# A change to a kernel

A Trainium2 kernel in raw Bass for eight cores. Each change is traced through the code before it is run; then its result is given, and at the end why.

## The inputs

The reference program's inputs, by name, type and shape, before any split over the cores:

~~~text
x: float32 [8, 224, 512]
ctx_1024: float32 [8, 750, 512]
L0_attn_Wq: float32 [512, 512]
L0_attn_Wkv_short: float32 [512, 1024]
L0_attn_Wkv_long: float32 [512, 1024]
L0_attn_Wo: float32 [512, 512]
L0_attn_mix_weight: float32 []
L0_attn_decay_factor: float32 []
L0_xattn_Wq: float32 [512, 512]
L0_xattn_Wkv: float32 [1024, 512]
L0_xattn_Wo: float32 [512, 512]
L0_ffn_router_w: float32 [512, 4]
L0_ffn_router_b: float32 [4]
L0_ffn_wq: float32 [4, 512, 512]
L0_ffn_bq: float32 [4, 512]
L0_ffn_wk: float32 [4, 512, 512]
L0_ffn_bk: float32 [4, 512]
L0_ffn_wv: float32 [4, 512, 512]
L0_ffn_bv: float32 [4, 512]
L0_ffn_wo: float32 [4, 512, 512]
L0_ffn_bo: float32 [4, 512]
~~~

## The kernel

This version passes the check below. Parts that the changes do not touch are left out, as marked.

~~~python
from contextlib import ExitStack
import concourse.bass as bass
from concourse import mybir
ALU = mybir.AluOpType
ACT = mybir.ActivationFunctionType
AX = mybir.AxisListType
F32 = mybir.dt.float32
F32R = mybir.dt.float32r
CORES, L, D, H, E, C = 8, 224, 512, 16, 4, 750
HD = D // H
T = L // 2
QT = L // T
KC = D // 128
M = KC
# ... lines 15 to 41 left out
def wait_read(eng, ring, job):
    eng.wait_ge(ring.freed(job), ring.at[job] // NA + 1)
# ... lines 44 to 73 left out
    for job in jobs:
# ... lines 75 to 77 left out
        for j, job in enumerate(jobs):
# ... lines 79 to 91 left out
def pe_channels(pe, ring, job, j, w, xnt, tiles=range(2)):
# ... lines 93 to 115 left out
    job = (p * R + r) * (M // 2) + j
# ... lines 117 to 162 left out
def pe_output(pe, ring, job, q, w, o):
    take_bank(pe, ring, job)
    pe_products(pe, ring.bank(job)[0:T, :],
                [([part[:, r, q * T:(q + 1) * T] for part in o], [part[:, r, :] for part in w])
                 for r in range(R)]).then_inc(ring.ready, 1)
# ... lines 168 to 183 left out
def dve_norm_rows(dve, normed, chain, c, q):
    veps, root, inv, rstd = (t[:, q:q + 1] for t in (c.veps, c.root, c.inv, c.rstd))
    c.normalised += 1
    chain.link(dve.bn_stats(c.stats[:, q, :], c.x_sb[:, q, :]))
    chain.link(dve.bn_aggr(c.mean_var[:, q, :], c.stats[:, q, :]))
    dve.tensor_scalar(veps, c.mean_var[:, q, 1:2], EPS, None, ALU.add).then_inc(c.root_in, 1)
    dve.wait_ge(c.root_out, c.normalised)
    chain.link(dve.reciprocal(inv, root))
    chain.link(dve.tensor_tensor(rstd, inv, inv, ALU.mult))
    chain.link(dve.tensor_tensor(rstd, rstd, veps, ALU.mult))
    chain.link(dve.tensor_scalar(rstd, rstd, -0.5, 1.5, ALU.mult, ALU.add))
    chain.link(dve.tensor_tensor(rstd, rstd, inv, ALU.mult))
    dve.tensor_scalar(c.xn[:, q, :], c.x_sb[:, q, :], c.mean_var[:, q, 0:1], rstd, ALU.subtract, ALU.mult
                      ).then_inc(normed, 1)
def dve_maxima(dve, g, st, n, p, r, j, neg_max):
    job = (p * R + r) * (M // 2) + j
# ... lines 200 to 207 left out
def dve_residual(dve, normed, chain, ring, stage, c):
    for q in range(QT):
        job = f"{stage}.out{q}"
        wait_done(dve, ring, job)
        dve.tensor_tensor(c.x_sb[:, q, :], c.x_sb[:, q, :], ring.bank(job)[0:T, :], ALU.add
# ... lines 213 to 215 left out
def dve_norm_groups(dve, g, chain, pv, recip, weighted, o_sb, factors, ahead_of):
    o_chain = Chain(dve, g.o_ready)
    for p in range(g.passes):
        for r in range(R):
# ... lines 220 to 225 left out
            dve.scalar_tensor_tensor(out=weighted[:] if p else o, in0=recip[:], scalar=factors[p],
                                     in1=bank[:, 0:L], op0=ALU.mult, op1=ALU.mult).then_inc(g.pv_free, 1)
            dve.wait_ge(g.pv_free, 3 + group)
            if p:
                o_chain.link(dve.tensor_tensor(o, o, weighted[:], ALU.add))
def dve_norm_split(dve, g, n, chain, o_chain, pv, recip, weighted, o_split, ahead_of):
    for r in range(R):
# ... lines 233 to 236 left out
        for span in spans:
            high, low = o_split[:, 0, r, span], o_split[:, 1, r, span]
            chain.link(dve.reciprocal(recip[:, span], bank[:, L:2 * L][:, span]))
            dve.tensor_tensor(high, recip[:, span], bank[:, span], ALU.mult)
            product = dve.tensor_tensor(weighted[:, span], recip[:, span], bank[:, span], ALU.mult)
# ... lines 242 to 246 left out
            o_chain.link(dve.tensor_tensor(low, weighted[:, span], high.bitcast(F32), ALU.subtract))
# ... lines 248 to 253 left out
def load_stack(eng, ready, r, stack, high, low, high_blocks, low_block):
    src = slice(HD * r, HD * (r + 1))
    for block in high_blocks:
        eng.dma_start(stack[HD * block:HD * (block + 1), r, :, :].bitcast(F32), high[src, :, :].bitcast(F32)
                      ).then_inc(ready, DMA)
    eng.dma_start(stack[HD * low_block:HD * (low_block + 1), r, :, :].bitcast(F32), low[src, :, :].bitcast(F32)
# ... lines 260 to 271 left out
class Common:
    def __init__(self, nc, ctx):
        def sb(name, shape, dt=F32):
            return ctx.enter_context(nc.sbuf_tensor(name, shape, dt))
# ... lines 276 to 279 left out
        self.x_sb = sb("x_sb", [T, QT, D])
# ... lines 281 to 289 left out
        self.router_w, self.router_bias = sb("router_w", [128, KC, E]), sb("router_bias", [T, E])
# ... lines 291 to 295 left out
        self.value_bias = sb("value_bias", [128, E, M])
# ... lines 297 to 301 left out
def attentions(nc, c, x_in, a_weights, mix, decay, dist_in, ident_in, ctx_in, x_weights, cos_in, sin_in, rot_in,
               e_weights, router_w, router_b, value_bias):
    with ExitStack() as ctx:
        def sb(name, shape, dt=F32, scope=ctx):
            return scope.enter_context(nc.sbuf_tensor(name, shape, dt))
# ... lines 307 to 314 left out
        at_join, at_norm = ["x.v0"], ["x.v1"]
        queries_x = ["x.q0", "x.q1"]
        at_stack, along_x = ["x.v2", "x.v3"], ["x.v4", "x.v5"]
        order = (["a.xnt0", "a.xnt1"] + split_a + values_a + along_scores + at_turn
                 + [job for jobs in along_tiles.values() for job in jobs] + at_join + ["a.out0", "a.out1"] + at_norm
                 + ["x.xnt0", "x.xnt1"] + queries_x + ["x.rq0", "x.rq1"] + at_stack
                 + along_x[:1] + ["x.max0"] + along_x[1:] + [f"x.max{r}" for r in range(1, R)] + ["x.out0", "x.out1"])
        turned = [job for job in order if job[:3] in ("x.r",) or job[2] == "r"]
        context_keys, turned_queries = ([job for job in turned if job[3] == what] for what in "kq")
        ring = BankRing(c.bank, order, new_sem, "ax")
# ... lines 325 to 371 left out
        with ExitStack() as early_scope:
            w_halves = [[sb(f"a_w_{half}{i}", [128, KC, D], F32R, early_scope) for half in ("high", "low")]
                        for i in range(2)]
            xnt_parts = [sb(f"a_xnt_{half}", [128, KC, L], F32R, early_scope) for half in ("high", "low")]
# ... lines 376 to 378 left out
        with ExitStack() as self_scope:
            w_values = {name: sb(f"a_w_{name}", [128, KC, D], F32, self_scope) for name in ("vs", "vl")}
            high = {name: sb(f"a_{name}_high", [128, M, L], F32R, self_scope) for name in names_a}
            low = {name: sb(f"a_{name}_low", [128, M, L], F32R, self_scope) for name in names_a}
# ... lines 383 to 422 left out
        x_order = [("job", k) for k in range(group_jobs + 2)] + [("turn", 0)]
        x_order += [("job", k) for k in range(group_jobs + 2, 2 * group_jobs)]
        first_mixed, mixed_tiles = 2 * group_jobs, (R - 2) * group_tiles
        for i in range(R * group_tiles):
            x_order.append(("tile", i))
            left = jobs_x - first_mixed
            jobs = [("job", first_mixed + k) for k in range(i * left // mixed_tiles, (i + 1) * left // mixed_tiles)
                    if i < mixed_tiles]
            pair = [("pair", i // 2 - 2)] * (i >= 4 and i % 2 == 0)
            x_order += jobs[:-1] + pair + [("values", i - 1)] * (i > 0) + jobs[-1:]
            r, t = divmod(i, group_tiles)
            if r < R - 1 and t == (0 if r == 0 else 1):
                x_order.append(("turn", r + 1))
        x_order += [("pair", R * group_tiles // 2 - 2), ("values", R * group_tiles - 1)]
# ... lines 437 to 442 left out
        with nc.Block() as block:
            @block.sync
            def _(sp):
                def load(to, source, sem):
                    sp.dma_start(to, source).then_inc(sem, DMA)
                for q in range(QT):
                    load(c.x_sb[:, q, :], x_in[q], x_loaded[q])
# ... lines 450 to 468 left out
                for r in range(R):
                    load_stack(sp, a.stack_ready[r], r, q_stack, high["q"], low["q"], *Q_BLOCKS)
                    load_stack(sp, a.stack_ready[r], r, k_stacks[0], high["ks"], low["ks"], *K_BLOCKS)
# ... lines 472 to 501 left out
            def _(pool):
# ... lines 503 to 508 left out
                for r in range(R):
                    load_stack(pool, long_ready[r], r, k_stacks[1], high["kl"], low["kl"], *K_BLOCKS)
                pool.wait_ge(tables_loaded, 3 * DMA)
                def cosines(job):
                    raw, _, cos_j, _, _ = rotated(job)
                    wait_done(pool, ring, job)
                    pool.tensor_tensor(raw, raw, cos_j, ALU.mult).then_inc(cos_ready, 1)
# ... lines 516 to 533 left out
                for k in range(x_pairs):
# ... lines 535 to 537 left out
                    pool.tensor_tensor(pair_space[k % len(pair_space)][0:CK], p_x[2 * k % x.slots][0:CK],
                                       p_x[(2 * k + 1) % x.slots][0:CK], ALU.add).then_inc(pair_added, 1)
            @block.scalar
            def _(act):
                act.sem_inc(a.exp_done, NST)
                def evacuate(job):
# ... lines 544 to 549 left out
                    if stage == "a" and what in names_a:
                        if what == "ks":
                            act.wait_ge(bias_ready, 1)
                        act.activation(high[what][:, 2 * j:2 * j + 2, :].rearrange("p c n -> p (c n)"),
# ... lines 554 to 629 left out
            def _(dve):
                chain = Chain(dve, a.dve_chain)
                dve.sem_inc(a.pv_free, 1)
                def sin_half(job):
# ... lines 634 to 638 left out
                    dve.tensor_tensor(blocks(sin_part[:, j % 2, 0:size], job), blocks(ring.bank(job)[:, 0:size], job),
                                      sin_j, ALU.mult).then_inc(ring.freed(job), 1)
                def rotate(job):
# ... lines 642 to 645 left out
                    dve.tensor_tensor(raw, raw, blocks(sin_part[:, j % 2, 0:size], job), ALU.add).then_inc(summed, 1)
# ... lines 647 to 655 left out
                chain.link(dve.tensor_scalar(slope[:], knobs[:, 1:2], -1.0, 1.0, ALU.mult, ALU.add))
                chain.link(dve.tensor_scalar(slope[:], slope[:], -1.0 / a.scale, None, ALU.mult))
                chain.link(dve.tensor_copy(slope_high[:], slope[:]))
                chain.link(dve.tensor_scalar(is_flat[:], slope[:], 0.0, None, ALU.is_equal))
                dve.tensor_tensor(key_scale[:], slope_high[:].bitcast(F32), is_flat[:], ALU.add)
                chain.link(dve.tensor_tensor(slope[:], slope[:], is_flat[:], ALU.add))
                chain.link(dve.reciprocal(exp_scale[:], slope[:]))
                chain.link(dve.tensor_tensor(exp_scale[:], exp_scale[:], key_scale[:], ALU.mult))
                chain.link(dve.tensor_copy(key_scale[:], exp_scale[:]))
                chain.link(dve.reciprocal(exp_scale[:], key_scale[:]))
                dve.tensor_scalar(exp_scale[:], exp_scale[:], a.scale, None, ALU.mult).then_inc(bias_ready, 1)
# ... lines 667 to 669 left out
                dve.tensor_scalar(diagonal[:], c.ident[0:T, 0:T], slope_high[0:T, 0:1].bitcast(F32), None, ALU.mult
# ... lines 671 to 682 left out
                for i, job in enumerate(split_a):
                    name, part = job[2:-1], slice(2 * int(job[-1]), 2 * int(job[-1]) + 2)
                    dve.wait_ge(a.high_ready, i + 1)
                    dve.scalar_tensor_tensor(
                        out=low[name][:, part, :].rearrange("p c n -> p (c n)"), in0=ring.bank(job)[:, 0:2 * L],
                        scalar=key_scale[:, 0:1] if name == "ks" else 1.0,
                        in1=high[name][:, part, :].rearrange("p c n -> p (c n)").bitcast(F32),
                        op0=ALU.mult, op1=ALU.subtract).then_inc(ring.freed(job), 1)
# ... lines 691 to 700 left out
                chain.link(dve.tensor_scalar(alpha[:, 0:1], alpha[:, 0:1], 1.0, None, ALU.add))
                chain.link(dve.reciprocal(alpha[:, 0:1], alpha[:, 0:1]))
                chain.link(dve.tensor_scalar(alpha[:, 1:2], alpha[:, 0:1], -1.0, 1.0, ALU.mult, ALU.add))
# ... lines 704 to 736 left out
                def divide(group):
                    dve.wait_ge(x.o_ready, len(halves) * (group + 1))
                    dve.tensor_tensor(o_sb[:, group, :], recip[:], c.pv[group % NPV][:, 0:L], ALU.mult
                                      ).then_inc(x.pv_free, 1)
                halves = [slice(q * T, (q + 1) * T) for q in range(QT)]
                for what, i in x_order:
# ... lines 743 to 748 left out
                    elif what == "turn":
# ... lines 750 to 758 left out
                for q, half in enumerate(halves):
                    invert(R - 1, half)
                    dve.wait_ge(x.o_ready, len(halves) * (R - 1) + (q + 1))
                    dve.tensor_tensor(o_sb[:, R - 1, half], recip[:, half], c.pv[(R - 1) % NPV][:, half], ALU.mult
# ... lines 763 to 765 left out
            def _(pe):
# ... lines 767 to 774 left out
                def step(job, k):
                    j, bank = int(job[-1]), ring.bank(job)
                    if k == 0:
# ... lines 778 to 780 left out
                        if job == "x.v0":
# ... lines 782 to 786 left out
                    if job[2] == "r" and job[3] == "q":
# ... lines 788 to 790 left out
                        last = True
                    elif job[2] == "r":
                        mm = pe.matmul(bank[:, 0:HALF], rot[:], k_raw[:, j // 2, (j % 2) * HALF:(j % 2 + 1) * HALF],
                                       start=True, stop=True)
                        last = True
                    elif job[2] == "k":
                        m, part = j // 2, slice((j % 2) * HALF, (j % 2 + 1) * HALF)
                        m, part = j // 2, slice((j % 2) * (C - CHUNK), (j % 2) * (C - CHUNK) + CHUNK)
                        last = k == KC - 1
                        mm = context_products(bank[:, 0:CHUNK], k, *[
                            [half[:, k, m * 128:(m + 1) * 128] for half in (x_high["k"], x_low["k"])],
                            [half[:, k, part] for half in (ctx_high, ctx_low)]])
                    else:
                        last = k == KC - 1
                        mm = context_products(bank[0:CK, :], k, *[
                            [half[:, k, j * CK:(j + 1) * CK] for half in (ctx_high, ctx_low)],
                            [half[:, k, :] for half in (x_high["v"], x_low["v"])]])
                    if last:
# ... lines 809 to 848 left out
                for q in range(QT):
                    pe_output(pe, ring, f"a.out{q}", q, [a_w["out"]], [o_sb])
# ... lines 851 to 870 left out
                def turn(r):
                    pe.wait_ge(x.score_read, (r + 1) * group_jobs)
                    take_bank(pe, ring, f"x.max{r}")
                    for q in range(QT):
                        mm = pe.transpose(ring.bank(f"x.max{r}")[0:M, q * T:(q + 1) * T],
                                          c.neg_max[:, 0, q, M * r:M * (r + 1)], c.ident[0:T, 0:T])
                    mm.then_inc(ring.ready, 1)
                def score_tile(i):
                    r, t = divmod(i, group_tiles)
                    if t == 0:
                        pe.wait_ge(x.max_in_stack, DMA * (r + 1))
                    if i == 0:
                        pe.wait_ge(x.score_read, first_mixed - 1)
                    elif i <= mixed_tiles:
                        pe.wait_ge(x.exp_done, i)
                    elif i == mixed_tiles + 1:
                        pe.wait_ge(x.score_read, jobs_x)
                    else:
                        pe.wait_ge(x.exp_done, i - 1)
                    for m in range(M):
                        mm = pe.matmul(c.st[tile_slot(i)][0:CK, m // 2, (m % 2) * L:(m % 2 + 1) * L],
                                       k_stack[0:x.rows[0], r, m, t * CK:(t + 1) * CK], q_stack[0:x.rows[0], r, m, :],
                                       start=True, stop=True)
                    mm.then_inc(x.st_ready, 1)
                def value_tile(i):
                    r, t = divmod(i, group_tiles)
                    pe.wait_ge(x.exp_done, i + 1)
                    if t == 0 and r >= NPV:
                        pe.wait_ge(x.pv_free, r - 1)
                    pe_value_products(pe, x, c.pv[r % NPV], r, t, c.ones, v, p_x[i % x.slots], i // 2 >= x_pairs)
                def sum_pair(k):
                    pe.wait_ge(pair_added, k + 1)
                    r, t = divmod(2 * k + 1, group_tiles)
                    for m in range(M):
                        mm = pe.matmul(c.pv[r % NPV][HD * m:HD * (m + 1), L:2 * L], c.ones[0:CK, :],
                                       pair_space[k % len(pair_space)][0:CK, m, :], start=False,
                                       stop=(t == group_tiles - 1), skip_group_check=True)
                    mm.then_inc(pair_summed, 1)
                pe.wait_ge(x_rows_set, DMA)
                for what, i in x_order:
                    if what == "job":
                        score_job(i)
                    elif what == "turn":
                        turn(i)
                    elif what == "tile":
                        score_tile(i)
                    elif what == "pair":
                        sum_pair(i)
                    else:
                        value_tile(i)
                pe.wait_ge(x_w_loaded["out"], DMA)
                pe.wait_ge(x.pv_free, R - 1)
                for q in range(QT):
                    pe.wait_ge(last_divided, q + 1)
                    pe_output(pe, ring, f"x.out{q}", q, [x_w["out"]], [o_sb])
                for q in range(QT):
                    pe.wait_ge(c.normed, q + 1)
                    for k in range(KC):
                        pe.transpose(c.st[0][:, k // 2, (k % 2) * L + q * T:(k % 2) * L + (q + 1) * T],
                                     c.xn[:, q, k * 128:(k + 1) * 128], c.ident[0:T, 0:T])
def load_expert_weight(eng, c, weights, j):
    e, i = WEIGHT_ORDER[j]
    slot = j % RAWS
    to, sem = c.w[:, RAW_SLOTS[slot], :, :], c.raw_loaded[slot]
    if i != OUT_WEIGHT:
        eng.dma_start(to, weights[i][e, :, :, :]).then_inc(sem, DMA)
        return
    for r in range(R):
        eng.dma_start(to[HD * r:HD * (r + 1), :, :],
                      weights[i][e, :, r, :].rearrange("(m d) n -> d m n", m=M)).then_inc(sem, DMA)
def experts(nc, c, weights, bq_in, bk_in, bo_in, out):
    with ExitStack() as ctx:
        def sb(name, shape, dt=F32):
            return ctx.enter_context(nc.sbuf_tensor(f"e_{name}", shape, dt))
        def new_sem(name):
            return ctx.enter_context(nc.semaphore(f"e_{name}"))
        last = E - 1
        pairs = M // 2
        turns = QT * pairs
        slots = 3
        scale = 0.5
# ... lines 952 to 961 stand in the diff
            order += [job for jobs in beside_scores[e] + beside_tiles[e] for job in jobs]
        order += [f"{last}.out0", f"{last}.out1"]
        ring = BankRing(c.bank, order, new_sem, "ring")
        loaded, raw_ready = new_sem("biases_loaded"), new_sem("raw_ready")
        split_high, split = new_sem("split_high"), new_sem("split")
        logits_ready, logits_read = new_sem("logits_ready"), new_sem("logits_read")
        shifted_ready, probs_ready = new_sem("shifted_ready"), new_sem("probs_ready")
        constants_set, picks_set = new_sem("constants_set"), new_sem("picks_set")
        mask_ready, diagonal_ready, gate_ready = new_sem("mask_ready"), new_sem("diagonal_ready"), new_sem("gate_ready")
        mask_spread, mask_copied = new_sem("mask_spread"), new_sem("mask_copied")
        w_rounded, w_ready = new_sem("w_rounded"), new_sem("w_ready")
        qk_ready, bo_added, stored = new_sem("qk_ready"), new_sem("bo_added"), new_sem("stored")
        score_ready, score_read = new_sem("score_ready"), new_sem("score_read")
        max_turned, max_copied = new_sem("max_turned"), new_sem("max_copied")
        st_ready, exp_done, p_used = new_sem("st_ready"), new_sem("exp_done"), new_sem("p_used")
        o_ready, last_divided, last_ready = new_sem("o_ready"), new_sem("last_divided"), new_sem("last_ready")
        chained = new_sem("dve_chain")
        w_high, w_low = (sb(f"w_{half}", [128, 4, KC, D], F32R) for half in ("high", "low"))
        xnt = sb("xnt", [128, 2, KC, L], F32R)
        raw = sb("raw", [128, KC, L])
# ... lines 982 to 988 stand in the diff
        bias = {"q": sb("bq", [128, E, M]), "k": sb("bk", [128, E, M])}
        bv, bo = c.value_bias, sb("bo", [T, E, D])
        shifted, probs, gate, mask = (sb(name, [T, E, QT]) for name in ("shifted", "probs", "gate", "mask"))
        logits = sb("logits", [T, E, QT])
        top, above = (sb(name, [T, QT]) for name in ("top", "above"))
        def scratch(i, columns=E * QT):
            return c.st[1][0:T, 0, i * E * QT:i * E * QT + columns]
        logits_too, rank, spread_mask = (scratch(i).rearrange("p (e t) -> p e t", e=E) for i in range(3))
        total = scratch(3, QT)
        one = sb("one", [T, 128])
        ones_row, diagonals = sb("ones_row", [T, 128], F32R), sb("diagonals", [T, E, QT, T], F32R)
        mask_row = sb("mask_row", [128, E, L], F32R)
        pick32, picks = sb("pick32", [128, HD]), sb("picks", [128, M, T], F32R)
        def halves_of_banks(ap):
            return ap.rearrange("p (a b) n -> p a (b n)", a=2)
        def per_token(ap):
            return ap.rearrange("p e t -> p t e")
        def over_tokens(ap):
            return ap.unsqueeze(1).broadcast_to([T, E, QT])
        def rows_of(r):
            return slice(HD * r, HD * (r + 1))
        o_last = raw
        last_parts = [(m, slice(0, L)) for m in range(M - 1)] + [(M - 1, slice(q * T, (q + 1) * T)) for q in range(QT)]
        with nc.Block() as block:
            @block.sync
            def _(sp):
                sp.dma_start(bias["q"][:], bq_in).then_inc(loaded, DMA)
                sp.dma_start(bias["k"][:], bk_in).then_inc(loaded, DMA)
                sp.dma_start(bo[:], bo_in.partition_broadcast(T)).then_inc(loaded, DMA)
                for j in range(RAWS_EARLY, len(WEIGHT_ORDER)):
                    if j >= RAWS:
                        sp.wait_ge(w_ready, j - RAWS + 1)
                    load_expert_weight(sp, c, weights, j)
                for q in range(QT):
                    wait_read(sp, ring, f"{last}.out{q}")
                    sp.dma_start(out[q], c.x_sb[:, q, :]).then_inc(stored, DMA)
                sp.wait_ge(stored, QT * DMA)
            @block.gpsimd
            def _(pool):
                pool.memset(neg_max[:], 0.0).then_inc(constants_set, 1)
                pool.memset(one[:], 1.0).then_inc(constants_set, 1)
                for j, (e, i) in enumerate(WEIGHT_ORDER[:-1]):
                    pool.wait_ge(w_rounded, j + 1)
                    pool.tensor_tensor(w_low[:, i], c.w[:, RAW_SLOTS[j % RAWS], :, :], w_high[:, i].bitcast(F32),
                                       ALU.subtract).then_inc(w_ready, 1)
            @block.scalar
            def _(act):
                def round_weight(e, i):
                    j = WEIGHT_ORDER.index((e, i))
                    if e > 0:
                        wait_done(act, ring, f"{e - 1}." + ("q1", "k1", "v1", "out1")[i])
                    act.wait_ge(c.raw_loaded[j % RAWS], raw_landed(j))
                    act.copy(w_high[:, i], c.w[:, RAW_SLOTS[j % RAWS], :, :]).then_inc(w_rounded, 1)
                def channels(job):
                    e, name, j = int(job[0]), job[2], int(job[3])
                    wait_done(act, ring, job)
                    for a in range(2):
                        m = 2 * j + a
                        ins = act.activation(qk[name][:, e % 2, m, :], ring.bank(job)[:, a * L:(a + 1) * L],
                                             ACT.Identity, bias=bias[name][:, e, m:m + 1])
                        if a == 0:
                            ins.then_inc(qk_ready, 1)
                    ins.then_inc(ring.freed(job), 1)
                def values(e, q):
                    job = f"{e}.v{q}"
                    wait_done(act, ring, job)
                    act.copy(v[:, e % 2, q, :], ring.bank(job)[0:T, :]).then_inc(ring.freed(job), 1)
                def add_value_bias(k):
                    m, span = last_parts[k]
                    act.wait_ge(last_divided, k + 1)
                    act.activation(o_last[:, m, span], o_last[:, m, span], ACT.Identity, bias=bv[:, last, m:m + 1]
                                   ).then_inc(last_ready, 1)
                def exps(e, i):
                    n = turns * e + i
                    act.wait_ge(st_ready, n + 1)
                    if n >= slots:
                        act.wait_ge(p_used, 2 * (n - slots + 1))
                    act.activation(p_sb[0:T, n % slots].rearrange("p r a n -> p r (a n)"), c.st_all[0:T, :, 0:2 * L],
                                   ACT.Exp, bias=mask[:, e, i % QT:i % QT + 1], scale=scale).then_inc(exp_done, 1)
                round_weight(0, 0)
                st = c.st[0][:, :, 0:2 * L]
                act.copy(halves_of_banks(raw[:]), st).then_inc(raw_ready, 1)
                act.copy(halves_of_banks(xnt[:, 0, :, :]), st).then_inc(split_high, 1)
                round_weight(0, 1)
                act.wait_ge(shifted_ready, 1)
                act.activation(probs[:], shifted[:], ACT.Exp).then_inc(probs_ready, 1)
                round_weight(0, 2)
                act.wait_ge(loaded, 3 * DMA)
                act.wait_ge(c.value_bias_loaded, DMA)
                channels("0.q0")
                channels("0.q1")
                round_weight(1, 0)
                channels("0.k0")
                channels("0.k1")
                round_weight(1, 1)
                for i in range(2):
# ... lines 1085 to 1095 stand in the diff
                    for j in range(turns):
                        for job in beside_scores[e][j]:
                            if job[2] in "qk":
                                channels(job)
                            elif job[2] == "v":
                                values(e, int(job[3]))
# ... lines 1102 to 1115 stand in the diff
            def _(dve):
                chain, o_chain = Chain(dve, chained), Chain(dve, o_ready)
                chain.link(dve.tensor_reduce(pick32[:], c.ident[:].rearrange("p (r d) -> p d r", r=R), AX.X, ALU.add))
                dve.tensor_copy(picks[:], pick32[:, 0:M].unsqueeze(2).broadcast_to([128, M, T])).then_inc(picks_set, 1)
                dve.wait_ge(split_high, 1)
                dve.tensor_tensor(halves_of_banks(xnt[:, 1, :, :]), c.st[0][:, :, 0:2 * L],
                                  halves_of_banks(xnt[:, 0, :, :]).bitcast(F32), ALU.subtract).then_inc(split, 1)
                dve.wait_ge(constants_set, 2)
                dve.tensor_copy(ones_row[:], one[:]).then_inc(picks_set, 1)
                dve.wait_ge(c.router_loaded, 2 * DMA)
                dve.wait_ge(logits_ready, 1)
                for q in range(QT):
                    ins = dve.tensor_tensor(logits[:, :, q:q + 1], c.pv[1][0:T, q * E:(q + 1) * E].unsqueeze(2),
                                            c.router_bias[:].unsqueeze(2), ALU.add)
                ins.then_inc(logits_read, 1)
                dve.wait_ge(logits_read, 1)
                dve.tensor_copy(logits_too, logits[:])
                chain.link(dve.tensor_reduce(top[:], per_token(logits[:]), AX.X, ALU.max))
                dve.tensor_tensor(shifted[:], logits_too, over_tokens(top[:]), ALU.subtract).then_inc(shifted_ready, 1)
                for e in range(E):
                    ins = dve.memset(rank[:, e, :], float(E - 1 - e))
                chain.link(ins)
                for i in range(E):
                    for j in range(i + 1, E):
                        chain.link(dve.tensor_tensor(above[:], logits[:, i, :], logits_too[:, j, :], ALU.is_ge))
                        dve.tensor_tensor(rank[:, j, :], rank[:, j, :], above[:], ALU.add)
                        chain.link(dve.tensor_tensor(rank[:, i, :], rank[:, i, :], above[:], ALU.subtract))
                chain.link(dve.tensor_scalar(rank, rank, 2.0, None, ALU.is_lt))
                chain.link(dve.tensor_scalar(spread_mask, rank, MASKED, -MASKED, ALU.mult, ALU.add))
                dve.tensor_tensor(diagonals[:].rearrange("p e q n -> p (e q) n"),
                                  c.ident[0:T, 0:T].unsqueeze(1).broadcast_to([T, E * QT, T]),
                                  scratch(2).unsqueeze(2).broadcast_to([T, E * QT, T]),
                                  ALU.mult).then_inc(diagonal_ready, 1)
                dve.tensor_copy(mask[:], spread_mask).then_inc(mask_ready, 1)
                dve.wait_ge(probs_ready, 1)
                chain.link(dve.tensor_reduce(total, per_token(probs[:]), AX.X, ALU.add))
                chain.link(dve.reciprocal(total, total))
                chain.link(dve.tensor_tensor(probs[:], probs[:], over_tokens(total), ALU.mult))
                dve.tensor_tensor(gate[:], probs[:], rank, ALU.mult).then_inc(gate_ready, 1)
                dve.wait_ge(gate_ready, 1)
                dve.wait_ge(loaded, 3 * DMA)
                dve.wait_ge(c.value_bias_loaded, DMA)
                def maxima(e, j):
                    pair, q = divmod(j, QT)
                    dve.wait_ge(score_ready, turns * e + j + 1)
                    dve.tensor_reduce(neg_max[:, q, :, 2 * pair:2 * pair + 2],
                                      c.st_all[0:T, :, 0:2 * L].rearrange("p r (a n) -> p r a n", a=2),
                                      AX.X, ALU.max, negate=True).then_inc(score_read, 1)
# ... lines 1164 to 1187 stand in the diff
                    chain.link(dve.tensor_tensor(bank[:, 0:L], recip[:], bank[:, 0:L], ALU.mult))
                    chain.link(dve.tensor_scalar(high, bank[:, 0:L], bv[:, e, m:m + 1], None, ALU.add))
                    o_chain.link(dve.scalar_tensor_tensor(out=low, in0=bank[:, 0:L], scalar=bv[:, e, m:m + 1],
                                                          in1=high.bitcast(F32), op0=ALU.add, op1=ALU.subtract))
                def divide_last(k):
                    m, span = last_parts[k]
                    bank = c.pv[m % NPV]
                    pair, a = divmod(m, 2)
                    dve.wait_ge(p_used, 2 * (turns * last + QT * (pair + 1) - 1) + a + 1)
                    chain.link(dve.reciprocal(recip[:, span], bank[:, L:2 * L][:, span]))
                    dve.tensor_tensor(o_last[:, m, span], recip[:, span], bank[:, span], ALU.mult
                                      ).then_inc(last_divided, 1)
                    dve.wait_ge(last_divided, k + 1)
                for e in range(E):
# ... lines 1202 to 1223 stand in the diff
                    add_output(last, q)
            @block.tensor
# ... lines 1226 to 1232 stand in the diff
                    pe.wait_ge(w_ready, WEIGHT_ORDER.index((e, i)) + 1)
                def do(job):
                    e, what, j = int(job[0]), job[2:-1], int(job[-1])
                    wait_weight(e, ["q", "k", "v", "out"].index(what))
                    if what == "v":
# ... lines 1238 to 1244 stand in the diff
                    pair, q = divmod(j, QT)
                    n = turns * e + j
                    if j == 0:
                        pe.wait_ge(gate_ready, 1)
                        pe.wait_ge(qk_ready, len(early) * (e + 1))
                        for job in early[1::2]:
                            wait_read(pe, ring, f"{e}.{job}")
                        if e:
                            pe.wait_ge(exp_done, n)
                    else:
                        pe.wait_ge(score_read, n)
                    for a in range(2):
                        m = 2 * pair + a
                        for r in range(R):
                            pe.matmul(c.st_all[0:T, r, a * L:(a + 1) * L],
                                      qk["q"][rows_of(r), e % 2, m, q * T:(q + 1) * T],
                                      qk["k"][rows_of(r), e % 2, m, :], start=True, stop=False)
                        for r in range(R):
                            mm = pe.matmul(c.st_all[0:T, r, a * L:(a + 1) * L], picks[rows_of(r), 0, :],
                                           mask_row[rows_of(r), e, :], start=False, stop=True)
                    mm.then_inc(score_ready, 1)
                def turn(e, pair):
                    pe.wait_ge(score_read, turns * e + QT * (pair + 1))
                    if pair:
                        pe.wait_ge(max_copied, pairs * e + pair)
                    elif e:
                        pe.wait_ge(o_ready, M * e - 1)
                    for q in range(QT):
                        mm = pe.transpose(c.pv[0][:, q * T:(q + 1) * T], neg_max[:, q].rearrange("p r d -> p (r d)"),
                                          c.ident[0:T, 0:T])
                    mm.then_inc(max_turned, 1)
                def score_tile(e, i):
                    pair, t = divmod(i, QT)
                    n = turns * e + i
                    if i == 0:
                        pe.wait_ge(max_copied, pairs * e + 1)
                        pe.wait_ge(score_read, turns * (e + 1))
                    else:
                        pe.wait_ge(exp_done, n)
                    if t == 0 and pair:
                        pe.wait_ge(max_copied, pairs * (e + 1))
                    for a in range(2):
                        m = 2 * pair + a
                        for r in range(R):
                            pe.matmul(c.st_all[0:T, r, a * L:(a + 1) * L],
                                      qk["k"][rows_of(r), e % 2, m, t * T:(t + 1) * T],
                                      qk["q"][rows_of(r), e % 2, m, :], start=True, stop=False)
                        for r in range(R):
                            mm = pe.matmul(c.st_all[0:T, r, a * L:(a + 1) * L], picks[rows_of(r), m, :],
                                           max_row[rows_of(r), pair, :], start=False, stop=True)
                    mm.then_inc(st_ready, 1)
                def value_tile(e, i):
                    pair, t = divmod(i, QT)
                    n = turns * e + i
                    if i == 0:
                        pe.wait_ge(max_copied, pairs * (e + 1))
                        for q in range(QT):
                            wait_read(pe, ring, f"{e}.v{q}")
                    pe.wait_ge(exp_done, n + 1)
                    for a in range(2):
                        m = 2 * pair + a
                        g = M * e + m
                        if t == 0 and e == last and pair:
                            pe.wait_ge(last_divided, m - NPV + 1)
                        elif t == 0 and g >= NPV:
                            pe.wait_ge(o_ready, g - NPV + 1)
                        for sums in range(2):
                            for r in range(R):
                                head = R * m + r
                                left = c.ones[0:T, :] if sums else v[:, e % 2, t, head * HD:(head + 1) * HD]
                                mm = pe.matmul(c.pv[m % NPV][rows_of(r), sums * L:(sums + 1) * L], left,
                                               p_sb[0:T, n % slots, r, a, :], start=(t == 0 and not sums),
                                               stop=(t == QT - 1), skip_group_check=True)
                        mm.then_inc(p_used, 1)
                pe.wait_ge(c.router_loaded, 2 * DMA)
                pe.wait_ge(raw_ready, 1)
                for q in range(QT):
                    mm = pe_products(pe, c.pv[1][0:T, q * E:(q + 1) * E],
                                     [([raw[:, k, q * T:(q + 1) * T]], [c.router_w[:, k, :]]) for k in range(KC)])
                mm.then_inc(logits_ready, 1)
# ... lines 1325 to 1333 left out
                do("0.v0")
                do("0.v1")
                pe.wait_ge(mask_copied, 2)
                def last_output(k):
                    m, span = last_parts[k]
                    pe.wait_ge(last_ready, k + 1)
                    for q in range(span.start // T, span.stop // T):
                        job = f"{last}.out{q}"
# ... lines 1342 to 1347 left out
                for e in range(E):
                    for j in range(turns):
                        if j == QT:
                            turn(e, 0)
                        scores(e, j)
                        if j == 0 and e:
                            value_tile(e - 1, turns - 1)
                        for job in beside_scores[e][j]:
                            do(job)
                    for i in range(turns):
                        score_tile(e, i)
                        if i == 0:
                            turn(e, 1)
                        for job in beside_tiles[e][i]:
# ... lines 1362 to 1367 left out
                value_tile(last, turns - 1)
                for k in range(2, len(last_parts)):
                    last_output(k)
def decoder_layer(nc, x, ctx_t, a_weights, mix, decay, dist, ident, x_weights, cos, sin, rot, router_w, router_b,
                  e_weights, bq, bk, bv, bo, out):
    with ExitStack() as ctx:
# ... lines 1374 to 1376 left out
        experts(nc, c, e_weights, bq, bk, bo, out)
def kernel(**inputs):
# ... lines 1379 to 1408 left out
    e_weights.append(shared("e_w_out", head_rows(get("L0_ffn_wo"))))
# ... lines 1410 to 1419 left out
    args = [
# ... lines 1421 to 1434 left out
        shared("bq", get("L0_ffn_bq").reshape(E, M, 128).transpose(2, 0, 1)),
        shared("bk", get("L0_ffn_bk").reshape(E, M, 128).transpose(2, 0, 1)),
        shared("bv", get("L0_ffn_bv")),
        shared("bo", get("L0_ffn_bo")),
# ... lines 1439 to 1443 left out
~~~

## The check

Each version is built for the chip and then run in the instruction-level simulator with its race detector on. The run must end, and the outputs must be finite and agree with the reference within bounds. A version can fail by a data race, a semaphore race, a deadlock, NaN or inf, wrong values, a read of memory that it has not written, or a refusal by the build. The simulator fills memory that was never written with NaN and refuses most reads of bytes that still belong to an earlier tile.

## Change 1, to the kernel above

~~~diff
--- before.py
+++ after.py
@@ -952,10 +952,10 @@
         early = ["q0", "q1", "k0", "k1"]
         beside_scores = [[[f"{e + 1}.{job}"] for job in early] for e in range(last)]
         beside_scores.append([[], [f"{last}.v0"], [f"{last}.v1"], [f"{last - 1}.out0"]])
-        beside_tiles = [[["1.v0"], ["1.v1"], [], []]]
+        beside_tiles = [[["1.v0"], [], [], ["1.v1"]]]
         for e in range(1, last - 1):
             beside_tiles.append([[f"{e - 1}.out0"], [f"{e - 1}.out1"], [f"{e + 1}.v0"], [f"{e + 1}.v1"]])
-        beside_tiles.append([[f"{last - 2}.out0"], [f"{last - 2}.out1"], [], []])
+        beside_tiles.append([[f"{last - 2}.out0"], [], [], [f"{last - 2}.out1"]])
         beside_tiles.append([[f"{last - 1}.out1"], [], [], []])
         order = [f"0.{job}" for job in early + ["v0", "v1"]]
         for e in range(E):
@@ -982,7 +982,7 @@
         qk = {name: sb(name, [128, 2, M, L]) for name in "qk"}
         v = sb("v", [T, 2, QT, D])
         p_sb = sb("p", [128, slots, R, 2, L])
-        o_split = sb("o_split", [128, 2, M, L], F32R)
+        o_split = sb("o_split", [128, 2, 2, M, L], F32R)
         recip = sb("recip", [128, L])
         neg_max = sb("neg_max", [T, QT, R, HD])
         max_row = sb("max_row", [128, pairs, L], F32R)
@@ -1085,11 +1085,11 @@
                     act.wait_ge(mask_spread, i + 1)
                     act.copy(mask_row[:, 2 * i:2 * i + 2, :].rearrange("p e n -> p (e n)"), c.pv[i][:, 0:2 * L]
                              ).then_inc(mask_copied, 1)
+                for q in range(QT):
+                    values(0, q)
                 round_weight(1, 2)
                 round_weight(0, 3)
                 act.wait_ge(mask_ready, 1)
-                for q in range(QT):
-                    values(0, q)
                 for e in range(E):
                     if 0 < e < last:
                         round_weight(e + 1, 2)
@@ -1102,14 +1102,13 @@
                         if j % QT == 1 and e + 2 < E:
                             round_weight(e + 2, j // QT)
                     for i in range(turns):
-                        if i == QT and e == 0:
-                            values(1, 0)
+                        if (e, i) in ((0, 1), (1, turns - 1)):
+                            values(e + 1, 0)
                         exps(e, i)
-                        if i == QT - 1 and 0 < e < last:
+                        if (e, i) in ((1, 1), (last - 1, turns - 1)):
                             round_weight(e, 3)
                         if i == turns - 1 and e < last - 1:
-                            for q in range(0 if e else 1, QT):
-                                values(e + 1, q)
+                            values(e + 1, 1)
                 for k in range(len(last_parts)):
                     add_value_bias(k)
             @block.vector
@@ -1164,24 +1163,25 @@
                 def max_rows(e, pair):
                     dve.wait_ge(max_turned, pairs * e + pair + 1)
                     dve.tensor_copy(max_row[:, pair, :], c.pv[0][:, 0:L]).then_inc(max_copied, 1)
-                def add_output_bias(e):
-                    for q in range(QT):
-                        if e:
-                            dve.wait_ge(bo_added, QT * (e - 1) + (q + 1))
-                        dve.scalar_tensor_tensor(out=c.x_sb[:, q, :], in0=bo[:, e, :], scalar=gate[:, e, q:q + 1],
-                                                 in1=c.x_sb[:, q, :], op0=ALU.mult, op1=ALU.add).then_inc(bo_added, 1)
+                def add_output_bias(e, q):
+                    if e:
+                        dve.wait_ge(bo_added, QT * (e - 1) + (q + 1))
+                    if e >= 3:
+                        wait_read(dve, ring, f"{e - 3}.out{q}")
+                    dve.scalar_tensor_tensor(out=c.x_sb[:, q, :], in0=bo[:, e, :], scalar=gate[:, e, q:q + 1],
+                                             in1=c.x_sb[:, q, :], op0=ALU.mult, op1=ALU.add).then_inc(bo_added, 1)
                 def add_output(e, q):
                     job = f"{e}.out{q}"
                     if e:
                         wait_read(dve, ring, f"{e - 1}.out{q}")
-                    dve.wait_ge(bo_added, QT * E)
+                    dve.wait_ge(bo_added, QT * min(e + 2, last) + (q + 1))
                     wait_done(dve, ring, job)
                     dve.scalar_tensor_tensor(out=c.x_sb[:, q, :], in0=ring.bank(job)[0:T, :],
                                              scalar=gate[:, e, q:q + 1], in1=c.x_sb[:, q, :],
                                              op0=ALU.mult, op1=ALU.add).then_inc(ring.freed(job), 1)
                 def divide(e, m):
                     bank = c.pv[m % NPV]
-                    high, low = o_split[:, 0, m, :], o_split[:, 1, m, :]
+                    high, low = o_split[:, e % 2, 0, m, :], o_split[:, e % 2, 1, m, :]
                     pair, a = divmod(m, 2)
                     dve.wait_ge(p_used, 2 * (turns * e + QT * (pair + 1) - 1) + a + 1)
                     chain.link(dve.reciprocal(recip[:], bank[:, L:2 * L]))
@@ -1202,22 +1202,30 @@
                     maxima(e, 0)
                     if e:
                         divide(e - 1, 2)
+                    else:
+                        add_output_bias(0, 0)
                     maxima(e, 1)
                     if e:
                         divide(e - 1, 3)
+                    else:
+                        add_output_bias(0, 1)
                     max_rows(e, 0)
                     maxima(e, 2)
+                    if e < last:
+                        add_output_bias(e + 1, 0)
                     maxima(e, 3)
+                    if e < last:
+                        add_output_bias(e + 1, 1)
                     max_rows(e, 1)
-                    if e == 0:
-                        for other in range(E):
-                            add_output_bias(other)
-                    else:
-                        for q in range(QT):
-                            add_output(e - 1, q)
+                    if e:
+                        add_output(e - 1, 0)
+                    if e and e != last - 1:
+                        add_output(e - 1, 1)
                     if e < last:
                         divide(e, 0)
                         divide(e, 1)
+                    if e == last - 1:
+                        add_output(e - 1, 1)
                 for k in range(len(last_parts)):
                     divide_last(k)
                 for q in range(QT):
@@ -1226,7 +1234,7 @@
             def _(pe):
                 w = [[half[:, i, :, :] for half in (w_high, w_low)] for i in range(4)]
                 xnt_parts = [xnt[:, half, :, :] for half in range(2)]
-                o_parts = [o_split[:, half, :, :] for half in range(2)]
+                o_parts = [[o_split[:, turn, half, :, :] for half in range(2)] for turn in range(2)]
                 last_weight = WEIGHT_ORDER.index((last, OUT_WEIGHT))
                 w_last = c.w[:, RAW_SLOTS[last_weight % RAWS], :, :]
                 def wait_weight(e, i):
@@ -1238,7 +1246,7 @@
                         pe_values(pe, ring, job, j, w[2], xnt_parts, T)
                     elif what == "out":
                         pe.wait_ge(o_ready, M * e + M)
-                        pe_output(pe, ring, job, j, w[3], o_parts)
+                        pe_output(pe, ring, job, j, w[3], o_parts[e % 2])
                     else:
                         pe_channels(pe, ring, job, j, w["qk".index(what)], xnt_parts)
                 def scores(e, j):
~~~

### Trace

1. The diff, hunk by hunk.
 - Job lists: `1.v1` moves from tile 1 to tile 3 of e=0, and `1.out1` from tile 1 to tile 3 of e=2.
 - `o_split` becomes [128, 2, 2, M, L], with a leading turn index.
 - ACT prologue: `values(0, q)` moves ahead of `round_weight(1, 2)`.
 - ACT tile loop: new places for `values(e+1, 0)` and `round_weight(2, 3)`.
 - DVE: `add_output_bias(e, q)` is per half with an extra `wait_read`; `add_output` waits on a smaller `bo_added`; `divide` writes `o_split[:, e % 2]`.
 - DVE main loop: biases are spread over the maxima; `add_output(1, 1)` goes after `divide(2, 0)` and `divide(2, 1)`.
 - PE: `o_parts[e % 2]` feeds the out jobs.

2. Ring order. `order` still concatenates scores then tiles, so the indices are 0.* 0–5, 1.q0..k1 6–9, 1.v0 10, 1.v1 11, 2.q0..k1 12–15, 0.out0 16, 0.out1 17, 2.v0 18, 2.v1 19, 3.q0..k1 20–23, 1.out0 24, 1.out1 25, 3.v0 26, 3.v1 27, 2.out0 28, 2.out1 29, 3.out 30–31. PE issues the jobs in the same sequence, since it walks the same lists, so ring positions and ready counts are unchanged.

3. Size of `o_split`. One turn is 2·4·224·4 = 7168 B per partition, now 14336 B. The printed tensors of `experts` come to about 157,000 B with it (w_high and w_low 65,536, p 21,504, qk 14,336, v and bo 8,192 each, and the smaller ones). `Common` adds x_sb and xn of 4,096 B each and `c.w` at 8,192 B per slot; its slot count is left out. Four slots would bring about 198,000 B against about 208 KiB. The total cannot be fully formed, and the printed lines show no overflow.

4. Can the two turns of `o_split` collide? `divide(1, m)` writes turn 1, unread before. `divide(2, 0)` writes turn 0, last read by 0.out0 and 0.out1. DVE ran `add_output(0, 0)` and `add_output(0, 1)` in e=1, each with `wait_done`, so both reads are finished. 1.out1 still reads turn 1 during e=2, while `divide(2, *)` touches only turn 0. For e=3 `divide_last` writes `o_last`, which is `raw`. The late 1.out1 is covered by the second turn.

5. `x_sb` updates, read-modify-write on DVE. Biases are issued as (0,0),(0,1),(1,0),(1,1) in e=0, (2,0),(2,1) in e=1, (3,0),(3,1) in e=2, so `bo_added` after bias(e,q) is 2e+q+1.
 - bias(e,q) waits 2(e−1)+q+1, exactly its predecessor on that half.
 - `add_output(0, q)` waits 2·2+q+1 = 5+q, bias(2,q).
 - bias(3,q) also waits `wait_read` on 0.out{q}, the last writer of that half.
 - `add_output(1, q)` waits 2·3+q+1 = 7+q, bias(3,q), and the read of 0.out{q}.
 - `add_output(2, q)` waits the read of 1.out{q}, and `add_output(3, q)` that of 2.out{q}.
 The chain on each half is unbroken. All `bo_added` increments come from one engine, whose queue the Trainium skill calls strict FIFO, and each is preceded by its wait. The first biases come after the waits for `gate_ready` and `loaded`.

6. Is every bias and output added once? Biases: experts 0–3, both halves. Outputs: e=1 gives (0,0),(0,1); e=2 gives (1,0) and, after the divides, (1,1); e=3 gives (2,0),(2,1); the tail gives (3,0),(3,1). None is missing or doubled.

7. ACT weight order. Pool pairs `w_rounded` counts with `WEIGHT_ORDER`, so the rounding order must not move. Before: (0,0),(0,1),(0,2),(1,0),(1,1),(1,2),(0,3),(2,0),(2,1),(2,2),(3,0),(3,1),(1,3),(3,2),(2,3). After: (1,3) at (e,i)=(1,1), (3,2) at the start of e=2, (2,3) at (2,3). The sequence is identical.

8. Prologue: can `values(0, q)` hang before `round_weight(1, 2)`? It needs 0.v0 and 0.v1, which need w(0,2), rounded earlier. `round_weight(1, 2)` itself waits for 0.v1 done, so ACT blocked on the same event already. No new dependence arises.

9. e=0 tiles. `values(1, 0)` precedes `exps(0, 1)`. PE issues score_tile 0, turn(0,1), then 1.v0, none of which needs `exp_done` 2; w(1,2) is rounded. score_tile(0,1) needs `exp_done` 1, already given. 1.v1 follows score_tile(0,3), and `values(1, 1)` follows `exps(0, 3)`. This closes.

10. e=1 tiles. `round_weight(1, 3)` after exps(1,1) waits for 0.out1, which PE issues after score_tile(1,1) with `o_ready` 4 from `divide(0, 3)`, already run after maxima(1,1). `values(2, 0)` before exps(1,3) needs 2.v0, issued after score_tile(1,2). Its ring bank may need an out job freed; DVE reaches `add_output(0, 0)` and `add_output(0, 1)` before `divide(1, 0)`, so nothing there depends on exps(1,3). score_tile(1,3) needs `exp_done` 7, incremented by exps(1,2) before that wait.

11. Is `v[:, 0, 0, :]` still read when `values(2, 0)` overwrites it? Its readers are among the value tiles n=0..3. exps(1,2) is n=6 and waits `p_used` ≥ 2·(6−3+1) = 8; at two increments per tile that means tiles 0–3 are complete, as the Trainium skill has matmuls start and complete in program order. ACT has therefore observed it before `values(2, 0)`. For e=3, exps(2,2) waited 16, covering n=4..7, before v[:, 1] is rewritten.

12. e=2, the cycle most worth testing. DVE: max_rows(2,1), add_output(1,0), divide(2,0), divide(2,1), add_output(1,1). The divides need `p_used` 2·9+1 = 19 and 20, the value tile at t=1. The PE lines placing value tiles among the jobs are left out. If 1.out1 stands ahead of that tile, it still only needs `o_ready` 8, w(1,3) and the bank of an earlier 3.k or 3.q job, which ACT frees in the scores. It never needs divide(2,·). ACT's `round_weight(2, 3)` waits for 1.out1 only after exps(2,3). No circle forms.

13. e=3. 3.v1 may wait for the bank of 1.out1, freed by `add_output(1, 1)` before maxima(3,0). 2.out0 at j=3 needs w(2,3), rounded before ACT enters e=3, and `o_ready` 12 from `divide(2, 3)` after maxima(3,1). Both are ahead in their queues.

14. Weighing. Operand shapes keep [128, M, L] per part, so PE slicing stays legal. The riskiest new access is `values(2, 0)` over the old `v` half, closed by the `p_used` ≥ 8 wait in `exps`; next is bias(3,q) after add_output(0,q), closed by `wait_read(dve, ring, f"{e - 3}.out{q}")`. The remaining doubt is the SBUF total. The forecast is a pass.

Verdict before the run: it passes the check (chance of passing: 88 in 100).

### Result

The version passed the check.

## Why change 1 passed

A near version deadlocked:

~~~text
DeadlockException: Deadlock detected!
simulate(): machine quiescent with 47 timeline(s) still parked — deadlock:
  core 0 I-2309: parked on SemWait { wait: SyncWait { sync_type: semaphore, id: 192, ant_name: Some("e_ring_bank_free0"), wait_mode: sem_ge_imm, wait_value: Some(16), wait_reg: None }, receive_overhead_ns: 0 }
  core 0 I-2346: parked on SemWait { wait: SyncWait { sync_type: semaphore, id: 209, ant_name: Some("e_w_rounded"), wait_mode: sem_ge_imm, wait_value: Some(15), wait_reg: None }, receive_overhead_ns: 35 }
[cut]
~~~

From that version to this one:

~~~diff
--- before.py
+++ after.py
@@ -1106,5 +1106,5 @@
                             values(e + 1, 0)
                         exps(e, i)
-                        if i == QT - 1 and 0 < e < last:
+                        if (e, i) in ((1, 1), (last - 1, turns - 1)):
                             round_weight(e, 3)
                         if i == turns - 1 and e < last - 1:
~~~

The easiest place to break was ACT's `round_weight(2, 3)`. For e > 0 it first does `wait_done` on `1.out1`, and this change moves that job behind `score_tile(2, 3)`. That tile waits for `exp_done` 11, which only `exps(2, 2)` supplies. `(e, i) in ((1, 1), (last - 1, turns - 1))` puts the rounding after `exps(2, 3)`, so `exps(2, 2)`, the one needed, is already issued.

The near version kept `if i == QT - 1 and 0 < e < last:`. At e=2 it rounds after `exps(2, 1)`: ACT waits for `1.out1`, PE waits for `exp_done` 11, and `exps(2, 2)` is stuck behind ACT. The message fits. `e_w_rounded` is parked at 15, and (2, 3) is the fifteenth rounding ACT issues, so the waiter is likely Pool. The wait on `e_ring_bank_free0` for 16 is likely the sync queue's `wait_read` of `3.out0`, a downstream victim. The engines of the two instructions are not named.

The same condition stood in the earlier passing kernel; there `1.out1` was beside tile 1, so it needed only exps already issued. The rule is the code's own order of waits on in-order queues. At e=1 the old and new conditions agree, and `0.out1` still stands at tile 1.

On a chip. No chip run of this version is shown, and a pass in the simulator leaves that open.

The trace in hindsight. Step 12 decided it: "ACT's `round_weight(2, 3)` waits for 1.out1 only after exps(2,3)"; the near run shows that this placement matters. It did not spell out the `exp_done` 11 that makes the earlier placement a cycle.

Step 5 is false where it says of the `bo_added` increments "each is preceded by its wait": `if e:` gives the two expert 0 biases no wait, and they need none, as no earlier bias exists on their half. Step 1's "a smaller `bo_added`" is not true of every call: for half 1 of experts 1 to 3 the wait is still 8, as `QT * E` was.

Steps 3 and 12 rested on left-out lines: the slot count of `c.w`, and where the value tiles stand among the jobs. The pass settles both doubts for this build and simulation: the memory fits and no circle forms.

To carry over. When a job moves later in one engine's list, find each other engine's wait for that job and check that it is not placed ahead of work the job's new position needs, here the exps that `score_tile` waits for.
